# A change to a kernel

A Trainium2 kernel in Tile for eight cores. Each change is traced through the code before it is run; then its result is given, and at the end why.

## The inputs

From the reference program:

~~~python
kernel_name = 'mk_seq_postln_d1_jaxref_r4_7eecaf'
~~~

The reference program's inputs, by name, type and shape, before any split over the cores:

~~~text
L0_attn_x: bfloat16 [16, 512, 256]
L0_attn_qkv_w: bfloat16 [256, 768]
L0_attn_qkv_b: bfloat16 [768]
L0_attn_rq_w: bfloat16 [256, 64]
L0_attn_rq_b: bfloat16 [64]
L0_attn_rkv_w: bfloat16 [256, 128]
L0_attn_rkv_b: bfloat16 [128]
L0_attn_rout_w: bfloat16 [64, 256]
L0_attn_rout_b: bfloat16 [256]
L0_attn_out_w: bfloat16 [256, 256]
L0_attn_out_b: bfloat16 [256]
L0_attn_gl_w: bfloat16 [16, 1]
L0_attn_gr_w: bfloat16 [16, 1]
L0_ffn_w_up: bfloat16 [1024, 256]
L0_ffn_w_down: bfloat16 [256, 1024]
~~~

## The kernel

This version passes the check below. Parts that the changes do not touch are left out, as marked.

~~~python
import numpy as np
import ml_dtypes
from concourse import bass, mybir
from concourse.libnrt import ArmIdentity, get_dma_mask_from_physical
from concourse.kernels.custom_comms.operand import DstId, remote_transfer
BF = mybir.dt.bfloat16
F32 = mybir.dt.float32
ACTF = mybir.ActivationFunctionType
OP = mybir.AluOpType
AX = mybir.AxisListType
ENG = mybir.EngineType
FORCE = False
PIECES = [(0, 0, 256), (0, 256, 256)] + [(1, 128 * m, 128) for m in range(4)]
def input_shard_spec():
    return {"L0_attn_x": (("core_a", "core_b", "hbm"), None, None)}
def _consts():
    bf = ml_dtypes.bfloat16
    p = np.arange(128)
    a = p[:, None]
    r = p[None, :]
    c = {}
    c["ident"] = np.eye(128)
    c["pool"] = (a // 8 == np.arange(16)[None, :])
    c["own"] = a < r
    prev = (a >= r) & ~((a == 0) & (r == 0))
# ... lines 26 to 29 left out
    NEG = -1e30
# ... lines 31 to 33 left out
    lr = [np.tile(np.arange(64)[None, :] < (128 * n + a) // 8, (1, 2)) for n in range(4)]
# ... lines 35 to 46 left out
    misc = np.zeros((128, 8), np.float32)
# ... lines 48 to 53 left out
def _target(arm):
    base = arm.logical - arm.logical % 8
    for k in range(8):
        a = ArmIdentity(int(arm) // 8 * 8 + k, n=128)
        if a.logical == base:
            return a
    raise AssertionError
def _arrivals(arm):
    n = 0
    for k in range(8):
        a = int(arm) // 8 * 8 + k
        if a != int(arm):
            n += bin(get_dma_mask_from_physical(a, int(arm))).count("1")
    return n
def _bcast(ap, n, pos):
    l = [list(e) for e in ap.ap]
    l.insert(pos, [0, n])
    return bass.AP(ap.tensor, ap.offset, l)
def kernel(tc, ins, outs):
# ... lines 73 to 78 left out
    V, S, G, T = nc.vector, nc.scalar, nc.gpsimd, nc.tensor
    from contextlib import ExitStack
    with ExitStack() as es:
        cpool = es.enter_context(tc.sbuf_pool(name="cst", bufs=1))
        wk = es.enter_context(tc.sbuf_pool(name="wk", bufs=2))
        psS = es.enter_context(tc.psum_pool(name="psS", bufs=2))
        psA = es.enter_context(tc.psum_pool(name="psA", bufs=1))
        psG = es.enter_context(tc.psum_pool(name="psG", bufs=3))
        dpool = es.enter_context(tc.tile_pool(name="land", bufs=1, space=bass.MemoryType.DRAM))
        land = [dpool.tile([8, PIECES[i][2], 256], BF, name=f"ld{i}") for i in range(6)]
        ov = out.rearrange("(r b) s d -> b r s d", b=2)
        def ct(shape, dt, name):
            return cpool.tile(shape, dt, name=name)
# ... lines 92 to 103 left out
        def W(k, v):
            return cb[:, off[k][0]:off[k][1]]
# ... lines 106 to 114 left out
        S.activation(out=wrm[:, 0:1], in_=zz[:, 0:1], func=ACTF.Exp)
        wps = psA.tile([128, 512], F32, name="wps", tag="A")
# ... lines 117 to 149 left out
        misc = cf[:, 168:176]
# ... lines 151 to 166 left out
        for t in range(2):
            V.tensor_copy(out=kmk[0][t][:, :, 0:128], in_=_bcast(zz[:, 0:128], 8, 1))
        V.tensor_copy(out=kmk[1][0][:], in_=_bcast(zz[:], 8, 1))
        G.memset(rvb[:], 0.0)
        for jj in range(2):
# ... lines 172 to 184 left out
        def kmk_dma(b, t, q):
            for j in range(8):
                q[j % len(q)].dma_start(out=kmk[b][t][16 * j:16 * j + 16, j, 128:640], in_=kT[b][16 * j:16 * j + 16, t, :])
        def f_x(b):
            for k in range(2):
                px = psG.tile([128, 512], BF, name="px", tag="G")
                for m in range(4):
                    T.transpose(px[:, 128 * m:128 * m + 128], xt[:, b, m, 128 * k:128 * k + 128], ident)
                V.tensor_copy(out=xT[b][:, k, :], in_=px[:])
        def f_bias():
            pb = psG.tile([128, 8], BF, name="pbc", tag="G")
            T.transpose(pb[:], brow[:], ident[0:8, 0:8])
            V.tensor_copy(out=bc[:, 0:6], in_=pb[:, 0:6])
        def f_k(b, t, eng):
            pk = psG.tile([128, 512], F32, name="pk", tag="G")
            for k in range(2):
                T.matmul(pk[:], lhsT=wqkv[:, k, 256 + 128 * t:384 + 128 * t], rhs=xT[b][:, k, :], start=k == 0, stop=k == 1)
            if eng is S:
                S.activation(out=kT[b][:, t, :], in_=pk[:], func=ACTF.Identity, bias=bc[:, 2 + t:3 + t], scale=1.0)
            else:
                V.tensor_scalar(out=kT[b][:, t, :], in0=pk[:], scalar1=bc[:, 2 + t:3 + t], scalar2=None, op0=OP.add)
            if b == 1:
                kmk_dma(b, t, [nc.sync])
        def f_q(b, t):
            pq = psG.tile([128, 512], F32, name="pq", tag="G")
            for k in range(2):
                T.matmul(pq[:], lhsT=wqkv[:, k, 128 * t:128 * t + 128], rhs=xT[b][:, k, :], start=k == 0, stop=k == 1)
            V.tensor_scalar(out=qT[b][:, t, :], in0=pq[:], scalar1=bc[:, t:t + 1], scalar2=None, op0=OP.add)
        def f_mask(b, t):
            for j in (0, 5, 1, 6, 2, 7, 3, 4):
                if j >= 5:
                    S.activation(out=kmk[b][t][:, j, 128:640], in_=kT[b][:, t, :], func=ACTF.Copy, scale=km_mask[:, j:j + 1])
                else:
                    V.tensor_scalar(out=kmk[b][t][:, j, 128:640], in0=kT[b][:, t, :], scalar1=km_mask[:, j:j + 1], scalar2=None, op0=OP.mult)
        def f_v(b, ms):
            for m in ms:
                pv = psG.tile([128, 256], F32, name="pv", tag="G")
                for k in range(2):
                    T.matmul(pv[:], lhsT=xT[b][:, k, 128 * m:128 * m + 128], rhs=wqkv[:, k, 512:768], start=k == 0, stop=k == 1)
                vv = vF[b][:, 1 + m, :].rearrange("p (h e) -> p h e", e=17)[:, :, 0:16]
                V.tensor_tensor(out=vv, in0=pv[:].rearrange("p (h e) -> p h e", e=16), in1=bvr[:, 0:256].rearrange("p (h e) -> p h e", e=16), op=OP.add)
        def f_pool(b):
            pp = psG.tile([128, 2, 64], F32, name="pp", tag="G")
            for k in range(2):
                for m in range(4):
                    T.matmul(pp[:, k, 16 * m:16 * m + 16], lhsT=xt[:, b, m, 128 * k:128 * k + 128], rhs=poolm, start=True, stop=True)
            V.tensor_copy(out=plT[b][:].rearrange("p k (d l) -> p k d l", d=2), in_=_bcast(pp[:], 2, 2))
        def f_rq(b):
            pr = psG.tile([128, 512], F32, name="pr", tag="G")
            for k in range(2):
                T.matmul(pr[:], lhsT=wl[:, k, 0:128], rhs=xT[b][:, k, :], start=k == 0, stop=k == 1)
            V.tensor_scalar(out=rqT[:, b, :], in0=pr[:], scalar1=bc[:, 4:5], scalar2=None, op0=OP.add)
        def f_rk(b):
            prk = psG.tile([128, 128], F32, name="prk", tag="G")
            for k in range(2):
                T.matmul(prk[:, 0:64], lhsT=wl[:, k, 128:256], rhs=plT[b][:, k, 0:64], start=k == 0, stop=k == 1)
            for k in range(2):
                T.matmul(prk[:, 64:128], lhsT=plT[b][:, k, :], rhs=wl[:, k, 256:320], start=k == 0, stop=k == 1)
            V.tensor_scalar(out=rkT[:, b, :], in0=prk[:, 0:64], scalar1=0.125, scalar2=bc[:, 5:6], op0=OP.mult, op1=OP.add)
            for j in range(4):
                V.tensor_scalar(out=rkb[:, b, j // 2, 64 * (j % 2):64 * (j % 2) + 64], in0=rkT[:, b, :], scalar1=km_mask[:, j:j + 1], scalar2=None, op0=OP.mult)
            for jj in range(2):
                V.scalar_tensor_tensor(
                    out=rvb[64 * jj:64 * jj + 64, b, :, 17 * jj:17 * jj + 16],
                    in0=prk[64 * jj:64 * jj + 64, 64:128].rearrange("p (g j e) -> p g j e", j=2, e=16)[:, :, jj, :], scalar=0.125,
                    in1=bvr[64 * jj:64 * jj + 64, 256:320].rearrange("p (g j e) -> p g j e", j=2, e=16)[:, :, jj, :],
                    op0=OP.mult, op1=OP.add)
        def lat_scores(b):
            pls = []
            for p in range(2):
                pz = psG.tile([128, 512], F32, name="pz", tag="G")
                T.matmul(pz[:], lhsT=rkb[:, b, p, :], rhs=rqT[:, b, :], start=True, stop=True)
                pl = wk.tile([128, 512], BF, name=f"pl{p}")
                S.activation(out=pl[:], in_=pz[:], func=ACTF.Exp, scale=0.25)
                V.tensor_tensor(out=pl[:], in0=pl[:], in1=lm, op=OP.mult)
                pls.append(pl)
            return pls
        def scores(b, n, t, prev):
            ps = psS.tile([128, 1024], F32, name="ps", tag="S")
            c = 128 * n + (0 if prev else 128)
            for j in range(8):
                T.matmul(ps[:, 128 * j:128 * j + 128], lhsT=kmk[b][t][:, j, c:c + 128], rhs=qT[b][:, t, 128 * n:128 * n + 128], start=True, stop=True)
            pt = wk.tile([128, 1024], BF, name="pt", bufs=6)
            S.activation(out=pt[:], in_=ps[:], func=ACTF.Exp, bias=misc[:, 3:4], scale=0.25)
            pm = pt[:].rearrange("p (h r) -> p h r", h=8)
            if not prev and t == 1 and n in (0, 2, 3):
                G.affine_select(out=pm, in_=pm, pattern=[[0, 8], [1, 128]], base=-1, channel_multiplier=-1, compare_op=OP.is_ge, fill=0.0)
            elif prev:
                G.affine_select(out=pm, in_=pm, pattern=[[0, 8], [-128, 128]], base=-1, channel_multiplier=129, compare_op=OP.is_ge, fill=0.0)
            else:
                V.tensor_tensor(out=pm, in0=pm, in1=_bcast(own_m, 8, 1), op=OP.mult)
            return pt
        def av(b, n, t, tiles, pa):
            for j in range(8):
                h = 8 * t + j
                o = pa[:, 17 * h:17 * h + 17]
                if n > 0:
                    T.matmul(o, lhsT=tiles[1][:, 128 * j:128 * j + 128], rhs=vF[b][:, n, 17 * h:17 * h + 17], start=True, stop=False)
                T.matmul(o, lhsT=tiles[0][:, 128 * j:128 * j + 128], rhs=vF[b][:, 1 + n, 17 * h:17 * h + 17], start=n == 0, stop=True)
        def finish_block(b, n, pls, pa):
            for p in range(2):
                T.matmul(pa[:, 272 + 34 * p:306 + 34 * p], lhsT=pls[p][:, 128 * n:128 * n + 128], rhs=rvb[:, b, p, :], start=True, stop=True)
            hp = tc.high_priority(400)
            hp.__enter__()
            pav = pa[:, 0:340].rearrange("p (h e) -> p h e", e=17)
            dn = dens[:, 4 * b + n, :]
            V.tensor_tensor(out=dn, in0=pav[:, :, 16], in1=smask[:, n, :], op=OP.add)
            rc = wk.tile([128, 20], F32, name="rc")
            V.reciprocal(out=rc[:], in_=dn)
            V.tensor_tensor(out=lo[:, 4 * b + n, 0:320].rearrange("p (h e) -> p h e", e=16), in0=pav[:, :, 0:16], in1=_bcast(rc[:], 16, 2), op=OP.mult)
            hp.__exit__(None, None, None)
        pls = {}
        pend = []
        pas = {}
        def flush():
            b, n, t, tiles = pend.pop(0)
            if t == 0:
                pas[b, n] = psA.tile([128, 512], F32, name="pa", tag="A")
            av(b, n, t, tiles, pas[b, n])
            if t == 1:
                finish_block(b, n, pls[b], pas[b, n])
        def step(b, n, t, fl=1):
            tiles = [scores(b, n, t, False)]
            if n > 0:
                tiles.append(scores(b, n, t, True))
            pend.append((b, n, t, tiles))
            for _ in range(fl):
                flush()
        def flag(bs):
            w = 80 * len(bs)
            d = dens[:, 4 * bs[0]:4 * bs[0] + 4 * len(bs), :].rearrange("p m h -> p (m h)")
            hp = tc.high_priority(400)
            hp.__enter__()
            c1 = wk.tile([128, 160], BF, name="c1")
            V.tensor_scalar(out=c1[:, 0:w], in0=d, scalar1=1e-30, scalar2=None, op0=OP.is_ge)
            c2 = wk.tile([128, 160], BF, name="c2")
            V.scalar_tensor_tensor(out=c2[:, 0:w], in0=d, scalar=1e30, in1=c1[:, 0:w], op0=OP.is_le, op1=OP.mult)
            hp.__exit__(None, None, None)
            return c2, w
        def load_flag(c2, w):
            pf = psG.tile([1, 160], F32, name="pf", tag="G")
            T.matmul(pf[:, 0:w], lhsT=ones_b[:], rhs=c2[:, 0:w], start=True, stop=True)
            fi = wk.tile([1, 1], mybir.dt.int32, name="fi")
            with nc.allow_low_precision("exact count"):
                V.tensor_reduce(out=fi[:], in_=pf[:, 0:w], axis=AX.X, op=OP.add)
            return fi, 128 * w
        def safe_attention(b):
            rm = W("rm", 0).rearrange("p (n c) -> p n c", n=4)
            lrm = W("lrm", 0).rearrange("p (n c) -> p n c", n=4)
            with tc.For_i(0, 4, 1) as n:
                q0 = bass.ds(n * 128, 128)
                pa = psG.tile([128, 512], F32, name="spa", tag="G")
                for u in range(10):
                    lat = u >= 8
                    t, jp = u // 4, u % 4
                    w = 64 if lat else 256
                    ps = psG.tile([128, 2, w], F32, name="sps", tag="G")
                    if lat:
                        T.matmul(ps[:].rearrange("p a c -> p (a c)"), lhsT=rqT[:, b, q0], rhs=rkb[:, b, u - 8, :], start=True, stop=True)
                        madd = lrm[:, bass.ds(n, 1), :].rearrange("p o (a c) -> p (o a) c", a=2)
                    else:
                        for i in range(2):
                            T.matmul(ps[:, i, :], lhsT=qT[b][:, t, q0], rhs=kmk[b][t][:, 2 * jp + i, bass.ds(n * 128, 256)], start=True, stop=True)
                        madd = _bcast(rm[:, bass.ds(n, 1), :].rearrange("p o c -> p (o c)"), 2, 1)
                    sm = wk.tile([128, 2, w], F32, name=f"sm{w}", bufs=1)
                    V.scalar_tensor_tensor(out=sm[:], in0=ps[:], scalar=0.25, in1=madd, op0=OP.mult, op1=OP.add)
                    mx = wk.tile([128, 2], F32, name="mx", bufs=1)
                    V.tensor_reduce(out=mx[:], in_=sm[:], axis=AX.X, op=OP.max)
                    V.tensor_scalar(out=mx[:], in0=mx[:], scalar1=-1.0, scalar2=None, op0=OP.mult)
                    sp = wk.tile([128, 2, w], BF, name=f"sp{w}", bufs=1)
                    for i in range(2):
                        S.activation(out=sp[:, i, :], in_=sm[:, i, :], func=ACTF.Exp, bias=mx[:, i:i + 1], scale=1.0)
                    nt = w // 64
                    pt = psG.tile([128, 4, 128], BF, name="spt", tag="G")
# ... lines 359 to 362 left out
                    st = wk.tile([128, 4, 128], BF, name="sst", bufs=1)
                    V.tensor_copy(out=st[:, 0:nt, :], in_=pt[:, 0:nt, :])
                    if lat:
                        p = u - 8
                        T.matmul(pa[:, 272 + 34 * p:306 + 34 * p], lhsT=st[:, 0, :], rhs=rvb[:, b, p, :], start=True, stop=True)
                    else:
                        for i in range(2):
                            h = 8 * t + 2 * jp + i
                            for k in range(2):
                                T.matmul(pa[:, 17 * h:17 * h + 17], lhsT=st[:, 2 * i + k, :],
                                         rhs=vF[b][:, bass.ds(n + k, 1), 17 * h:17 * h + 17].rearrange("p o e -> p (o e)"), start=k == 0, stop=k == 1)
                pav = pa[:, 0:340].rearrange("p (h e) -> p h e", e=17)
                rc = wk.tile([128, 20], F32, name="src", bufs=1)
                V.reciprocal(out=rc[:], in_=pav[:, :, 16])
                V.tensor_tensor(out=rc[:], in0=rc[:], in1=nsmask[:, bass.ds(n, 1), :].rearrange("p o h -> p (o h)"), op=OP.mult)
                V.tensor_tensor(out=lo[:, bass.ds(n + 4 * b, 1), 0:320].rearrange("p o (h e) -> p (o h) e", e=16), in0=pav[:, :, 0:16], in1=_bcast(rc[:], 16, 2), op=OP.mult)
        def guard(bs, flagged, after=ACTF.Exp):
            fi, full = flagged
            r = nc.values_load(fi[0:1, 0:1], min_val=0, max_val=full)
            with tc.If(r < (1000000 if FORCE else full), preferred_fallthrough_block=False):
                for b in bs:
                    safe_attention(b)
                if after != ACTF.Exp:
                    S.activation(out=wrm[:, 1:2], in_=zz[:, 0:1], func=after)
        glb = ct([128, 128], BF, "glb")
        grb = ct([128, 128], BF, "grb")
        rwT = ct([128, 2, 128], BF, "rwT")
        RG = ct([128, 256], BF, "RG")
        RW = ct([128, 256], BF, "RW")
        nwr = ct([128, 256], BF, "nwr")
        woh = ct([128, 2, 256], BF, "woh")
        ones_b = ct([128, 1], BF, "onesb")
        V.memset(ones_b[:], 1.0)
        def gate_weights():
            pt_ = psG.tile([128, 260], BF, name="prt", tag="G")
# ... lines 398 to 401 left out
            V.tensor_copy(out=bc[:, 6:8], in_=pt_[:, 256:258])
            G.tensor_scalar(out=grb[:], in0=blk, scalar1=bc[:, 7:8], scalar2=None, op0=OP.mult)
            G.tensor_scalar(out=glb[:], in0=blk, scalar1=bc[:, 6:7], scalar2=None, op0=OP.mult)
            G.tensor_scalar(out=woh[:], in0=wo[:], scalar1=0.5, scalar2=None, op0=OP.mult)
            G.tensor_scalar(out=nwr[:], in0=wr[:], scalar1=-1.0, scalar2=None, op0=OP.mult)
            yield
            pg = psG.tile([128, 512], F32, name="pg", tag="G")
            for t in range(2):
# ... lines 410 to 412 left out
            V.tensor_copy(out=RG[:], in_=pg[:, 0:256])
            V.tensor_tensor(out=RW[:], in0=pg[:, 256:512], in1=obr[:], op=OP.add)
            yield
        wuT = ct([128, 2, 1024], BF, "wuT")
        wdT = ct([128, 8, 256], BF, "wdT")
        def ternary(src, which):
            sc = wk.tile([128, 2048], BF, name=f"sc{which}", bufs=1)
            ab = wk.tile([128, 1], F32, name="ab")
            S.activation(out=sc[:], in_=src[:], func=ACTF.Abs, accum_out=ab[:])
            yield
            pb = psG.tile([128, 1], F32, name="pb", tag="G")
            T.matmul(pb[:], lhsT=ones_f, rhs=ab[:], start=True, stop=True)
            th = wk.tile([128, 2], F32, name="th")
            V.tensor_scalar(out=th[:, 0:1], in0=pb[:], scalar1=0.5 / 262144.0, scalar2=None, op0=OP.mult)
            V.tensor_scalar(out=th[:, 1:2], in0=pb[:], scalar1=-0.5 / 262144.0, scalar2=None, op0=OP.mult)
            ng = wk.tile([128, 2048], BF, name=f"ng{which}", bufs=1)
            V.tensor_scalar(out=ng[:], in0=src[:], scalar1=th[:, 1:2], scalar2=None, op0=OP.is_lt)
            yield
            V.tensor_scalar(out=sc[:], in0=src[:], scalar1=th[:, 0:1], scalar2=None, op0=OP.is_gt)
            for c in range(4):
                G.tensor_tensor(out=ng[:, 512 * c:512 * c + 512], in0=sc[:, 512 * c:512 * c + 512], in1=ng[:, 512 * c:512 * c + 512], op=OP.subtract)
            yield
            yield
            for hf in range(2):
                pw = psG.tile([128, 1024], BF, name="pw", tag="G")
                if which == 0:
                    for ft in range(8):
                        T.transpose(pw[:, 128 * ft:128 * ft + 128], ng[:, 256 * ft + 128 * hf:256 * ft + 128 * hf + 128], ident)
                    V.tensor_copy(out=wuT[:, hf, :], in_=pw[:])
                else:
                    for f4 in range(4):
                        ft = 4 * hf + f4
                        for dt in range(2):
                            T.transpose(pw[:, 256 * f4 + 128 * dt:256 * f4 + 128 * dt + 128], ng[:, 1024 * dt + 128 * ft:1024 * dt + 128 * ft + 128], ident)
                    V.tensor_copy(out=wdT[:, 4 * hf:4 * hf + 4, :], in_=pw[:].rearrange("p (f d) -> p f d", f=4))
                yield
        xn = ct([128, 2, 4, 256], BF, "xn")
        xnT = [[ct([128, 2, 256], BF, f"xnT{b}{mp}") for mp in range(2)] for b in range(2)]
        t1s = ct([128, 8], F32, "t1s")
        e2s = ct([128, 8], F32, "e2s")
        def gate(b):
            for n in range(4):
                ptr = psG.tile([128, 384], BF, name="ptr", tag="G")
                for t in range(3):
                    T.transpose(ptr[:, 128 * t:128 * t + 128], lo[:, 4 * b + n, 128 * t:128 * t + 128], ident)
                V.tensor_copy(out=lT[b][:, :, 128 * n:128 * n + 128], in_=ptr[:].rearrange("p (t c) -> p t c", t=3))
                if n % 2:
                    yield
            for t in range(2):
                pz = psG.tile([128, 512], F32, name="pgz", tag="G")
                T.matmul(pz[:], lhsT=glb[:], rhs=lT[b][:, t, :], start=True, stop=False)
                T.matmul(pz[:], lhsT=RG[:, 128 * t:128 * t + 128], rhs=lT[b][:, 2, :], start=False, stop=True)
                th = wk.tile([128, 512], BF, name="gth")
                S.activation(out=th[:], in_=pz[:], func=ACTF.Tanh, scale=0.5)
                pr = psG.tile([128, 512], F32, name="pgr", tag="G")
                T.matmul(pr[:], lhsT=ident, rhs=lT[b][:, t, :], start=True, stop=False)
                T.matmul(pr[:], lhsT=nwr[:, 128 * t:128 * t + 128], rhs=lT[b][:, 2, :], start=False, stop=True)
                V.scalar_tensor_tensor(out=uT[b][:, t, :], in0=th[:], scalar=1.0, in1=pr[:], op0=OP.add, op1=OP.mult)
                yield
        def ln1(b, mp):
            hp = tc.high_priority(300)
            hp.__enter__()
            po = psG.tile([128, 2, 256], F32, name="po", tag="G")
            mv = wk.tile([128, 2, 2], F32, name="mv")
            c = slice(4 * b + 2 * mp, 4 * b + 2 * mp + 2)
            for i in range(2):
                m = 2 * mp + i
                sl = slice(128 * m, 128 * m + 128)
                for t in range(2):
                    T.matmul(po[:, i, :], lhsT=uT[b][:, t, sl], rhs=woh[:, t, :], start=t == 0, stop=False)
                T.matmul(po[:, i, :], lhsT=lT[b][:, 2, sl], rhs=RW[:], start=False, stop=False)
                for k in range(2):
                    T.matmul(po[:, i, 128 * k:128 * k + 128], lhsT=xT[b][:, k, sl], rhs=ident, start=False, stop=k == 1)
            for i in range(2):
                st = wk.tile([128, 6], F32, name="st")
                V.bn_stats(out=st[:], in_=po[:, i, :])
                V.bn_aggr(out=mv[:, i, :], in_=st[:])
            vv = wk.tile([128, 2, 2], F32, name="vv")
            V.tensor_tensor(out=vv[:], in0=_bcast(mv[:, :, 1], 2, 2), in1=_bcast(misc[:, 2:6:3], 2, 1), op=OP.add)
            rs = wk.tile([128, 2, 2], F32, name="rs")
            G.tensor_tensor(out=rs[:], in0=vv[:], in1=_bcast(misc[:, 0:2], 2, 1), op=OP.pow)
            t1 = t1s[:, c]
            V.tensor_tensor(out=t1, in0=rs[:, :, 0], in1=rs[:, :, 1], op=OP.mult)
            V.tensor_scalar(out=t1, in0=t1, scalar1=1e-8, scalar2=None, op0=OP.add)
            V.reciprocal(out=t1, in_=t1)
            s2 = wk.tile([128, 2], F32, name="s2")
            V.tensor_tensor(out=s2[:], in0=rs[:, :, 0], in1=t1, op=OP.mult)
            nb = wk.tile([128, 2], F32, name="nb")
            V.scalar_tensor_tensor(out=nb[:, 0:1], in0=mv[:, 0, 0:1], scalar=-1.0, in1=s2[:, 0:1], op0=OP.mult, op1=OP.mult)
            V.scalar_tensor_tensor(out=e2s[:, c], in0=t1, scalar=1e-5, in1=t1, op0=OP.mult, op1=OP.mult)
            if b == 0:
                V.tensor_scalar(out=xn[:, b, 2 * mp, :], in0=po[:, 0, :], scalar1=mv[:, 0, 0:1], scalar2=s2[:, 0:1], op0=OP.subtract, op1=OP.mult)
            else:
                S.activation(out=xn[:, b, 2 * mp, :], in_=po[:, 0, :], func=ACTF.Identity, bias=nb[:, 0:1], scale=s2[:, 0:1])
            V.tensor_scalar(out=xn[:, b, 2 * mp + 1, :], in0=po[:, 1, :], scalar1=mv[:, 1, 0:1], scalar2=s2[:, 1:2], op0=OP.subtract, op1=OP.mult)
            hp.__exit__(None, None, None)
            yield
        def xnorm_t(b, mp):
            xnp = psG.tile([128, 2, 2, 128], BF, name="xnp", tag="G")
            for i in range(2):
                for k in range(2):
                    T.transpose(xnp[:, k, i, :], xn[:, b, 2 * mp + i, 128 * k:128 * k + 128], ident)
            V.tensor_copy(out=xnT[b][mp][:].rearrange("p k (i c) -> p k i c", i=2), in_=xnp[:])
            yield
        hT = [[[ct([128, 4, 256], BF, f"hT{b}{mp}{q}") for q in range(2)] for mp in range(2)] for b in range(2)]
        h2 = [[[ct([128, 4, 256], BF, f"h2{b}{mp}{q}") for q in range(2)] for mp in range(2)] for b in range(2)]
        om = [ct([128, PIECES[i][2] // 128, 256], BF, f"om{i}") for i in range(6)]
        def up(b, mp):
            for q in range(2):
                ph = psS.tile([128, 4, 256], F32, name="ph", tag="S")
                for i in range(4):
                    ft = 4 * q + i
                    for k in range(2):
                        T.matmul(ph[:, i, :], lhsT=wuT[:, k, 128 * ft:128 * ft + 128], rhs=xnT[b][mp][:, k, :], start=k == 0, stop=k == 1)
                hh = hT[b][mp][q]
                S.activation(out=hh[:], in_=ph[:], func=ACTF.Gelu)
                eng = G if b == 0 and q == 0 else V
                eng.tensor_tensor(out=h2[b][mp][q][:], in0=hh[:], in1=hh[:], op=OP.mult)
                yield
        def down(b, mp):
            c = slice(4 * b + 2 * mp, 4 * b + 2 * mp + 2)
            pss = psG.tile([128, 2], F32, name="pss", tag="G")
            pds = psS.tile([128, 2, 512], F32, name="pds", tag="S")
            ri = wk.tile([128, 2], F32, name="ri")
            mv = wk.tile([128, 2, 2], F32, name="mw")
            y = wk.tile([128, 2, 256], F32, name="y")
            rs = wk.tile([128, 2], F32, name="rt")
            for mm in range(2):
                for ft in range(8):
                    T.matmul(pss[:, mm:mm + 1], lhsT=h2[b][mp][ft // 4][:, ft % 4, 128 * mm:128 * mm + 128], rhs=ones_b[:], start=ft == 0, stop=ft == 7)
            for i in range(2):
                sl = slice(128 * i, 128 * i + 128)
                for ft in range(8):
                    T.matmul(pds[:, i, 0:256], lhsT=hT[b][mp][ft // 4][:, ft % 4, sl], rhs=wdT[:, ft, :], start=ft == 0, stop=ft == 7)
            yield
            if b == 0:
                V.tensor_scalar(out=ri[:], in0=pss[:], scalar1=1.0 / 1024.0, scalar2=None, op0=OP.mult)
                G.tensor_tensor(out=ri[:], in0=ri[:], in1=_bcast(misc[:, 1], 2, 1), op=OP.pow)
            else:
                S.activation(out=ri[:], in_=pss[:], func=ACTF.Sqrt, scale=1.0 / 1024.0)
            V.tensor_scalar(out=ri[:], in0=ri[:], scalar1=1e-8, scalar2=None, op0=OP.add)
            V.reciprocal(out=ri[:], in_=ri[:])
            V.tensor_tensor(out=ri[:], in0=ri[:], in1=t1s[:, c], op=OP.mult)
            yield
            for i in range(2):
                m = 2 * mp + i
                V.scalar_tensor_tensor(out=y[:, i, :], in0=pds[:, i, 0:256], scalar=ri[:, i:i + 1], in1=xn[:, b, m, :], op0=OP.mult, op1=OP.add)
                st = wk.tile([128, 6], F32, name="su")
                V.bn_stats(out=st[:], in_=y[:, i, :])
                V.bn_aggr(out=mv[:, i, :], in_=st[:])
                if b == 1:
                    S.activation(out=rs[:, i:i + 1], in_=mv[:, i, 1:2], func=ACTF.Sqrt, bias=e2s[:, 4 * b + m:4 * b + m + 1], scale=1.0)
                    V.reciprocal(out=rs[:, i:i + 1], in_=rs[:, i:i + 1])
                    V.tensor_scalar(out=om[2 + m][:, 0, :], in0=y[:, i, :], scalar1=mv[:, i, 0:1], scalar2=rs[:, i:i + 1], op0=OP.subtract, op1=OP.mult)
            if b == 0:
                vv = wk.tile([128, 2], F32, name="vw")
                V.tensor_tensor(out=vv[:], in0=mv[:, :, 1], in1=e2s[:, c], op=OP.add)
                G.tensor_tensor(out=rs[:], in0=vv[:], in1=_bcast(misc[:, 0], 2, 1), op=OP.pow)
                for i in range(2):
                    V.tensor_scalar(out=om[mp][:, i, :], in0=y[:, i, :], scalar1=mv[:, i, 0:1], scalar2=rs[:, i:i + 1], op0=OP.subtract, op1=OP.mult)
            yield
        def send(cc, ids):
            for arm in tc.SwitchCoreId([ENG.Pool, ENG.SP], n=128):
                me = arm.logical % 8
                if me == 0:
                    if ids[0] == 0:
                        cc.wait_entry_barrier(synchronizes=[l[:] for l in land])
                    for i in ids:
                        cc.wait_inc(cc.sems[i], _arrivals(arm), acquire=[land[i][:]])
                    for i in ids:
                        b, o, w = PIECES[i]
                        nc.sync.dma_start(out=ov[b, 0, o:o + w, :].rearrange("(m p) d -> p m d", p=128), in_=om[i][:])
                        nc.sync.dma_start(out=ov[b, 1:8, o:o + w, :], in_=land[i][1:8])
                else:
                    tgt = _target(arm)
                    mask = get_dma_mask_from_physical(int(arm), int(tgt))
                    for i in ids:
                        cc.remote_dma_fused([remote_transfer(
                            dst_ids=[DstId(tgt.pa.rid, tgt.pa.pnc)], dma_engine_mask=mask,
                            remote_sem=cc.sems[i].sem, src=om[i][:],
                            dst=land[i][me].rearrange("(m p) d -> p m d", p=128))])
        def run(g, k=1000):
            for _ in range(k):
                if next(g, 0) == 0:
                    return
        def chain(*gs):
            for g in gs:
                yield from g
        def gap(k):
            for _ in range(k):
                yield
        def weave(main, fill, k):
            while next(main, 0) != 0:
                run(fill, k)
            run(fill)
        es.enter_context(tc.manual_schedule(engines={ENG.PE, ENG.Activation}))
        t0, t1_ = ternary(wun, 0), ternary(wdn, 1)
        gw = gate_weights()
        f_x(0)
# ... lines 612 to 616 left out
        f_q(0, 1)
        step(0, 0, 0, 0)
        f_mask(0, 1)
        f_v(0, range(2))
        step(0, 0, 1, 0)
        f_v(0, range(2, 4))
        f_pool(0)
        f_rq(0)
        step(0, 1, 0, 0)
        f_rk(0)
        f_x(1)
        step(0, 1, 1)
        pls[0] = lat_scores(0)
        f_k(1, 0, V)
        step(0, 2, 0)
        run(t0, 1)
        f_k(1, 1, V)
        f_q(1, 0)
        step(0, 2, 1, 2)
        f_q(1, 1)
        f_v(1, range(1))
        run(t0, 1)
        step(0, 3, 0)
        f_v(1, range(1, 4))
        f_pool(1)
        run(t0, 1)
        run(t1_, 1)
        step(0, 3, 1)
        f_rq(1)
        f_rk(1)
        run(gw, 1)
        step(1, 0, 0)
        run(t1_, 1)
        step(1, 0, 1)
        pls[1] = lat_scores(1)
        run(gw)
        run(t1_, 1)
        f0 = load_flag(*flag([0]))
        step(1, 1, 0)
        run(t0)
        guard([0], f0)
        step(1, 1, 1)
        g0 = gate(0)
        run(g0, 2)
        step(1, 2, 0)
        run(g0, 1)
        step(1, 2, 1)
        run(g0)
        step(1, 3, 0)
        run(ln1(0, 0))
        step(1, 3, 1)
        run(ln1(0, 1))
        run(t1_)
        flush()
        run(xnorm_t(0, 0))
        u = up(0, 0)
        run(u, 1)
        flush()
        f1 = flag([1])
        with tc.collective(replica_groups=[list(range(8))], shared_outs=[l[:] for l in land], sems=6) as cc:
            run(xnorm_t(0, 1))
            f1 = load_flag(*f1)
            run(u)
            guard([1], f1, ACTF.Gelu)
            g1 = gate(1)
            run(g1, 2)
            u = up(0, 1)
            run(u, 1)
            run(g1, 1)
            run(u)
            run(g1)
            d0, d1 = down(0, 0), down(0, 1)
            run(d0, 1)
            run(ln1(1, 0))
            run(ln1(1, 1))
            run(d1, 1)
            run(d0)
            send(cc, [0])
            run(d1)
            send(cc, [1])
            for mp in range(2):
                run(xnorm_t(1, mp))
                run(up(1, mp))
            d0, d1 = down(1, 0), down(1, 1)
            run(d0, 1)
            run(d1, 1)
            run(d0)
            run(d1)
            send(cc, [2, 3, 4, 5])
~~~

## The check

Each version is built for the chip and then run in the instruction-level simulator with its race detector on. The run must end, and the outputs must be finite and agree with the reference within bounds. A version can fail by a data race, a semaphore race, a deadlock, NaN or inf, wrong values, a read of memory that it has not written, or a refusal by the build. The simulator fills memory that was never written with NaN and refuses most reads of bytes that still belong to an earlier tile. Tile gives a tile its slot at its first write; tiles of one tag take their slots in the order in which the code first writes them, while other ready work may be reordered; a deadlock over slots is found when the kernel is built.

## Change 1, to the kernel above

~~~diff
--- before.py
+++ after.py
@@ -267,7 +267,7 @@
             pt = wk.tile([128, 1024], BF, name="pt", bufs=6)
             S.activation(out=pt[:], in_=ps[:], func=ACTF.Exp, bias=misc[:, 3:4], scale=0.25)
             pm = pt[:].rearrange("p (h r) -> p h r", h=8)
-            if not prev and t == 1 and n in (0, 2, 3):
+            if not prev and t == 1 and (n in (0, 2) or n == 3 and b == 0):
                 G.affine_select(out=pm, in_=pm, pattern=[[0, 8], [1, 128]], base=-1, channel_multiplier=-1, compare_op=OP.is_ge, fill=0.0)
             elif prev:
                 G.affine_select(out=pm, in_=pm, pattern=[[0, 8], [-128, 128]], base=-1, channel_multiplier=129, compare_op=OP.is_ge, fill=0.0)
@@ -289,11 +289,13 @@
             pav = pa[:, 0:340].rearrange("p (h e) -> p h e", e=17)
             dn = dens[:, 4 * b + n, :]
             V.tensor_tensor(out=dn, in0=pav[:, :, 16], in1=smask[:, n, :], op=OP.add)
+            if n == 3:
+                flags[b] = flag([b])
             rc = wk.tile([128, 20], F32, name="rc")
             V.reciprocal(out=rc[:], in_=dn)
             V.tensor_tensor(out=lo[:, 4 * b + n, 0:320].rearrange("p (h e) -> p h e", e=16), in0=pav[:, :, 0:16], in1=_bcast(rc[:], 16, 2), op=OP.mult)
             hp.__exit__(None, None, None)
-        pls = {}
+        pls, flags = {}, {}
         pend = []
         pas = {}
         def flush():
@@ -313,13 +315,10 @@
         def flag(bs):
             w = 80 * len(bs)
             d = dens[:, 4 * bs[0]:4 * bs[0] + 4 * len(bs), :].rearrange("p m h -> p (m h)")
-            hp = tc.high_priority(400)
-            hp.__enter__()
             c1 = wk.tile([128, 160], BF, name="c1")
             V.tensor_scalar(out=c1[:, 0:w], in0=d, scalar1=1e-30, scalar2=None, op0=OP.is_ge)
             c2 = wk.tile([128, 160], BF, name="c2")
             V.scalar_tensor_tensor(out=c2[:, 0:w], in0=d, scalar=1e30, in1=c1[:, 0:w], op0=OP.is_le, op1=OP.mult)
-            hp.__exit__(None, None, None)
             return c2, w
         def load_flag(c2, w):
             pf = psG.tile([1, 160], F32, name="pf", tag="G")
@@ -470,8 +469,6 @@
                 V.scalar_tensor_tensor(out=uT[b][:, t, :], in0=th[:], scalar=1.0, in1=pr[:], op0=OP.add, op1=OP.mult)
                 yield
         def ln1(b, mp):
-            hp = tc.high_priority(300)
-            hp.__enter__()
             po = psG.tile([128, 2, 256], F32, name="po", tag="G")
             mv = wk.tile([128, 2, 2], F32, name="mv")
             c = slice(4 * b + 2 * mp, 4 * b + 2 * mp + 2)
@@ -491,6 +488,7 @@
             V.tensor_tensor(out=vv[:], in0=_bcast(mv[:, :, 1], 2, 2), in1=_bcast(misc[:, 2:6:3], 2, 1), op=OP.add)
             rs = wk.tile([128, 2, 2], F32, name="rs")
             G.tensor_tensor(out=rs[:], in0=vv[:], in1=_bcast(misc[:, 0:2], 2, 1), op=OP.pow)
+            yield
             t1 = t1s[:, c]
             V.tensor_tensor(out=t1, in0=rs[:, :, 0], in1=rs[:, :, 1], op=OP.mult)
             V.tensor_scalar(out=t1, in0=t1, scalar1=1e-8, scalar2=None, op0=OP.add)
@@ -505,7 +503,6 @@
             else:
                 S.activation(out=xn[:, b, 2 * mp, :], in_=po[:, 0, :], func=ACTF.Identity, bias=nb[:, 0:1], scale=s2[:, 0:1])
             V.tensor_scalar(out=xn[:, b, 2 * mp + 1, :], in0=po[:, 1, :], scalar1=mv[:, 1, 0:1], scalar2=s2[:, 1:2], op0=OP.subtract, op1=OP.mult)
-            hp.__exit__(None, None, None)
             yield
         def xnorm_t(b, mp):
             xnp = psG.tile([128, 2, 2, 128], BF, name="xnp", tag="G")
@@ -515,62 +512,80 @@
             V.tensor_copy(out=xnT[b][mp][:].rearrange("p k (i c) -> p k i c", i=2), in_=xnp[:])
             yield
         hT = [[[ct([128, 4, 256], BF, f"hT{b}{mp}{q}") for q in range(2)] for mp in range(2)] for b in range(2)]
-        h2 = [[[ct([128, 4, 256], BF, f"h2{b}{mp}{q}") for q in range(2)] for mp in range(2)] for b in range(2)]
+        h2 = [[[ct([128, 4, 256], BF, f"h2{mp}{q}") for q in range(2)] for mp in range(2)]] * 2
         om = [ct([128, PIECES[i][2] // 128, 256], BF, f"om{i}") for i in range(6)]
-        def up(b, mp):
-            for q in range(2):
-                ph = psS.tile([128, 4, 256], F32, name="ph", tag="S")
-                for i in range(4):
-                    ft = 4 * q + i
-                    for k in range(2):
-                        T.matmul(ph[:, i, :], lhsT=wuT[:, k, 128 * ft:128 * ft + 128], rhs=xnT[b][mp][:, k, :], start=k == 0, stop=k == 1)
-                hh = hT[b][mp][q]
-                S.activation(out=hh[:], in_=ph[:], func=ACTF.Gelu)
-                eng = G if b == 0 and q == 0 else V
-                eng.tensor_tensor(out=h2[b][mp][q][:], in0=hh[:], in1=hh[:], op=OP.mult)
-                yield
-        def down(b, mp):
-            c = slice(4 * b + 2 * mp, 4 * b + 2 * mp + 2)
-            pss = psG.tile([128, 2], F32, name="pss", tag="G")
-            pds = psS.tile([128, 2, 512], F32, name="pds", tag="S")
-            ri = wk.tile([128, 2], F32, name="ri")
-            mv = wk.tile([128, 2, 2], F32, name="mw")
-            y = wk.tile([128, 2, 256], F32, name="y")
-            rs = wk.tile([128, 2], F32, name="rt")
+        def up(b, mp, q):
+            ph = psS.tile([128, 4, 256], F32, name="ph", tag="S")
+            for i in range(4):
+                ft = 4 * q + i
+                for k in range(2):
+                    T.matmul(ph[:, i, :], lhsT=wuT[:, k, 128 * ft:128 * ft + 128], rhs=xnT[b][mp][:, k, :], start=k == 0, stop=k == 1)
+            S.activation(out=hT[b][mp][q][:], in_=ph[:], func=ACTF.Gelu)
+        def square(b, mp, q, eng):
+            hh = hT[b][mp][q]
+            eng.tensor_tensor(out=h2[b][mp][q][:], in0=hh[:], in1=hh[:], op=OP.mult)
+        pss_t, pds_t, ri_t, y_t, mv_t, rs_t = {}, {}, {}, {}, {}, {}
+        def down_mm(b, mp):
+            if (b, 0) not in pss_t or b == 1:
+                pss_t[b, mp] = psG.tile([128, 4], F32, name="pss", tag="G")
+            pss = pss_t[b, mp if b == 1 else 0]
+            pds = pds_t[b, mp] = (psA.tile([128, 2, 256], F32, name="pda", tag="A") if mp == 0 else
+                                  psS.tile([128, 2, 512], F32, name="pds", tag="S"))
             for mm in range(2):
+                cc_ = mm + (2 * mp if b == 0 else 0)
                 for ft in range(8):
-                    T.matmul(pss[:, mm:mm + 1], lhsT=h2[b][mp][ft // 4][:, ft % 4, 128 * mm:128 * mm + 128], rhs=ones_b[:], start=ft == 0, stop=ft == 7)
+                    T.matmul(pss[:, cc_:cc_ + 1], lhsT=h2[b][mp][ft // 4][:, ft % 4, 128 * mm:128 * mm + 128], rhs=ones_b[:], start=ft == 0, stop=ft == 7)
             for i in range(2):
                 sl = slice(128 * i, 128 * i + 128)
                 for ft in range(8):
                     T.matmul(pds[:, i, 0:256], lhsT=hT[b][mp][ft // 4][:, ft % 4, sl], rhs=wdT[:, ft, :], start=ft == 0, stop=ft == 7)
-            yield
+        def ln2_root(b, mp):
+            n = 4 if b == 0 else 2
+            ri = ri_t[b, mp] = wk.tile([128, n], F32, name=f"ri{n}")
             if b == 0:
-                V.tensor_scalar(out=ri[:], in0=pss[:], scalar1=1.0 / 1024.0, scalar2=None, op0=OP.mult)
-                G.tensor_tensor(out=ri[:], in0=ri[:], in1=_bcast(misc[:, 1], 2, 1), op=OP.pow)
+                V.tensor_scalar(out=ri[:], in0=pss_t[b, mp][:, 0:n], scalar1=1.0 / 1024.0, scalar2=None, op0=OP.mult)
+                G.tensor_tensor(out=ri[:], in0=ri[:], in1=_bcast(misc[:, 1], n, 1), op=OP.pow)
             else:
-                S.activation(out=ri[:], in_=pss[:], func=ACTF.Sqrt, scale=1.0 / 1024.0)
+                S.activation(out=ri[:], in_=pss_t[b, mp][:, 0:n], func=ACTF.Sqrt, scale=1.0 / 1024.0)
+            y_t[b] = y_t.get(b) or wk.tile([128, 4, 256], F32, name=f"y{b}", bufs=1)
+            mv_t[b, mp] = wk.tile([128, n, 2], F32, name=f"mw{n}")
+            rs_t[b, mp] = wk.tile([128, n], F32, name=f"rt{n}")
+        def ln2_recip(b, mp):
+            n = 4 if b == 0 else 2
+            ri = ri_t[b, mp]
             V.tensor_scalar(out=ri[:], in0=ri[:], scalar1=1e-8, scalar2=None, op0=OP.add)
             V.reciprocal(out=ri[:], in_=ri[:])
-            V.tensor_tensor(out=ri[:], in0=ri[:], in1=t1s[:, c], op=OP.mult)
-            yield
-            for i in range(2):
-                m = 2 * mp + i
-                V.scalar_tensor_tensor(out=y[:, i, :], in0=pds[:, i, 0:256], scalar=ri[:, i:i + 1], in1=xn[:, b, m, :], op0=OP.mult, op1=OP.add)
+            V.tensor_tensor(out=ri[:], in0=ri[:], in1=t1s[:, 4 * b + 2 * mp:4 * b + 2 * mp + n], op=OP.mult)
+        def ln2_y(b, m):
+            mp = m // 2 if b == 1 else 0
+            i = m - 2 * mp
+            y = y_t[b][:, m, :]
+            V.scalar_tensor_tensor(out=y, in0=pds_t[b, m // 2][:, m % 2, 0:256], scalar=ri_t[b, mp][:, i:i + 1], in1=xn[:, b, m, :], op0=OP.mult, op1=OP.add)
+            if b == 1:
                 st = wk.tile([128, 6], F32, name="su")
-                V.bn_stats(out=st[:], in_=y[:, i, :])
-                V.bn_aggr(out=mv[:, i, :], in_=st[:])
-                if b == 1:
-                    S.activation(out=rs[:, i:i + 1], in_=mv[:, i, 1:2], func=ACTF.Sqrt, bias=e2s[:, 4 * b + m:4 * b + m + 1], scale=1.0)
-                    V.reciprocal(out=rs[:, i:i + 1], in_=rs[:, i:i + 1])
-                    V.tensor_scalar(out=om[2 + m][:, 0, :], in0=y[:, i, :], scalar1=mv[:, i, 0:1], scalar2=rs[:, i:i + 1], op0=OP.subtract, op1=OP.mult)
-            if b == 0:
-                vv = wk.tile([128, 2], F32, name="vw")
-                V.tensor_tensor(out=vv[:], in0=mv[:, :, 1], in1=e2s[:, c], op=OP.add)
-                G.tensor_tensor(out=rs[:], in0=vv[:], in1=_bcast(misc[:, 0], 2, 1), op=OP.pow)
-                for i in range(2):
-                    V.tensor_scalar(out=om[mp][:, i, :], in0=y[:, i, :], scalar1=mv[:, i, 0:1], scalar2=rs[:, i:i + 1], op0=OP.subtract, op1=OP.mult)
-            yield
+                V.bn_stats(out=st[:], in_=y)
+                V.bn_aggr(out=mv_t[b, mp][:, i, :], in_=st[:])
+        def ln2_st(b):
+            st = wk.tile([128, 4, 6], F32, name="su4")
+            for m in range(4):
+                V.bn_stats(out=st[:, m, :], in_=y_t[b][:, m, :])
+            for m in range(4):
+                V.bn_aggr(out=mv_t[b, 0][:, m, :], in_=st[:, m, :])
+        def ln2_rstd(b):
+            vv = wk.tile([128, 4], F32, name="vw")
+            V.tensor_tensor(out=vv[:], in0=mv_t[b, 0][:, :, 1], in1=e2s[:, 4 * b:4 * b + 4], op=OP.add)
+            G.tensor_tensor(out=rs_t[b, 0][:], in0=vv[:], in1=_bcast(misc[:, 0], 4, 1), op=OP.pow)
+        def ln2_sqrt(b, m):
+            i = m % 2
+            S.activation(out=rs_t[b, m // 2][:, i:i + 1], in_=mv_t[b, m // 2][:, i, 1:2], func=ACTF.Sqrt, bias=e2s[:, 4 * b + m:4 * b + m + 1], scale=1.0)
+        def ln2_out(b, m):
+            mp = m // 2 if b == 1 else 0
+            i = m - 2 * mp
+            rs = rs_t[b, mp]
+            if b == 1:
+                V.reciprocal(out=rs[:, i:i + 1], in_=rs[:, i:i + 1])
+            o = om[2 + m][:, 0, :] if b == 1 else om[m // 2][:, m % 2, :]
+            V.tensor_scalar(out=o, in0=y_t[b][:, m, :], scalar1=mv_t[b, mp][:, i, 0:1], scalar2=rs[:, i:i + 1], op0=OP.subtract, op1=OP.mult)
         def send(cc, ids):
             for arm in tc.SwitchCoreId([ENG.Pool, ENG.SP], n=128):
                 me = arm.logical % 8
@@ -651,7 +666,7 @@
         pls[1] = lat_scores(1)
         run(gw)
         run(t1_, 1)
-        f0 = load_flag(*flag([0]))
+        f0 = load_flag(*flags[0])
         step(1, 1, 0)
         run(t0)
         guard([0], f0)
@@ -659,47 +674,80 @@
         g0 = gate(0)
         run(g0, 2)
         step(1, 2, 0)
+        run(t1_, 1)
         run(g0, 1)
         step(1, 2, 1)
+        run(t1_)
         run(g0)
-        step(1, 3, 0)
-        run(ln1(0, 0))
-        step(1, 3, 1)
-        run(ln1(0, 1))
-        run(t1_)
-        flush()
-        run(xnorm_t(0, 0))
-        u = up(0, 0)
-        run(u, 1)
-        flush()
-        f1 = flag([1])
+        l00, l01, l10, l11 = [ln1(b, mp) for b in range(2) for mp in range(2)]
+        with tc.manual_schedule(engines={ENG.PE, ENG.Activation, ENG.DVE, ENG.Pool}):
+            step(1, 3, 0)
+            run(l00, 1)
+            step(1, 3, 1)
+            run(l00)
+            run(l01, 1)
+            flush()
+            run(xnorm_t(0, 0))
+            up(0, 0, 0)
+            flush()
+            run(l01)
+            f1 = load_flag(*flags[1])
+            run(xnorm_t(0, 1))
+            up(0, 0, 1)
+            square(0, 0, 0, G)
         with tc.collective(replica_groups=[list(range(8))], shared_outs=[l[:] for l in land], sems=6) as cc:
-            run(xnorm_t(0, 1))
-            f1 = load_flag(*f1)
-            run(u)
             guard([1], f1, ACTF.Gelu)
-            g1 = gate(1)
-            run(g1, 2)
-            u = up(0, 1)
-            run(u, 1)
-            run(g1, 1)
-            run(u)
-            run(g1)
-            d0, d1 = down(0, 0), down(0, 1)
-            run(d0, 1)
-            run(ln1(1, 0))
-            run(ln1(1, 1))
-            run(d1, 1)
-            run(d0)
-            send(cc, [0])
-            run(d1)
-            send(cc, [1])
-            for mp in range(2):
-                run(xnorm_t(1, mp))
-                run(up(1, mp))
-            d0, d1 = down(1, 0), down(1, 1)
-            run(d0, 1)
-            run(d1, 1)
-            run(d0)
-            run(d1)
+            with tc.manual_schedule(engines={ENG.PE, ENG.Activation, ENG.DVE, ENG.Pool}):
+                square(0, 0, 1, G)
+                g1 = gate(1)
+                run(g1, 2)
+                up(0, 1, 0)
+                square(0, 1, 0, G)
+                run(g1)
+                up(0, 1, 1)
+                run(l10, 1)
+                run(l11, 1)
+                square(0, 1, 1, V)
+                down_mm(0, 0)
+                run(l10)
+                run(l11)
+                down_mm(0, 1)
+                run(xnorm_t(1, 0))
+                ln2_root(0, 0)
+                up(1, 0, 0)
+                ln2_recip(0, 0)
+                for m in range(4):
+                    ln2_y(0, m)
+                run(xnorm_t(1, 1))
+                up(1, 0, 1)
+                square(1, 0, 0, V)
+                ln2_st(0)
+                square(1, 0, 1, V)
+                up(1, 1, 0)
+                ln2_rstd(0)
+                up(1, 1, 1)
+                square(1, 1, 0, V)
+                down_mm(1, 0)
+                square(1, 1, 1, V)
+                for m in range(4):
+                    ln2_out(0, m)
+            send(cc, [0, 1])
+            with tc.manual_schedule(engines={ENG.PE, ENG.Activation, ENG.DVE, ENG.Pool}):
+                down_mm(1, 1)
+                ln2_root(1, 0)
+                ln2_recip(1, 0)
+                ln2_y(1, 0)
+                ln2_sqrt(1, 0)
+                ln2_y(1, 1)
+                ln2_sqrt(1, 1)
+                ln2_out(1, 0)
+                ln2_root(1, 1)
+                ln2_recip(1, 1)
+                ln2_out(1, 1)
+                ln2_y(1, 2)
+                ln2_sqrt(1, 2)
+                ln2_y(1, 3)
+                ln2_sqrt(1, 3)
+                ln2_out(1, 2)
+                ln2_out(1, 3)
             send(cc, [2, 3, 4, 5])
~~~

### Trace

1. The diff, hunk by hunk.
 - `scores`: own mask for b=1, n=3, t=1 moves from Pool to DVE.
 - `finish_block`: at n=3 it stores `flags[b] = flag([b])`; `flags` is a new dict.
 - `flag`, `ln1`: priority contexts removed; `ln1` gains a `yield` after the Pool `pow`.
 - `h2`: one set of four tiles serves both b (`* 2`).
 - `up` is split by q, and `square` is separate.
 - `down` becomes `down_mm`, `ln2_root`, `ln2_recip`, `ln2_y`, `ln2_st`, `ln2_rstd`, `ln2_sqrt`, `ln2_out`. For mp=0, `pds` moves to psA tag A; b=0 shares one `pss` [128,4].
 - Driver: `flags[...]` replaces `flag([...])`, `t1_` runs earlier, three `manual_schedule` windows add DVE and Pool, and pieces 0 and 1 go in one `send`.

2. Mask. Does the DVE branch compute the same mask? The removed select keeps r - a - 1 >= 0, so a < r; `c["own"] = a < r` is the same. The lines cutting `own_m` out are left out, but this branch already used it for t=0.

3. Are `flags[0]` and `flags[1]` set before use? The first three steps push without flushing, and step(0,1,1) flushes one, leaving three pending. step(0,2,0) flushes (0,0,1). step(0,2,1,2) flushes two, leaving (0,2,0),(0,2,1). From there each step flushes the entry two back, so step(1,0,1) flushes (0,3,1) and sets `flags[0]`; `load_flag(*flags[0])` follows. Later, step(1,3,0) flushes (1,2,0), step(1,3,1) flushes (1,2,1), and the two bare flushes take (1,3,0) and (1,3,1). `load_flag(*flags[1])` follows the second. At the call, `dens` rows 4b to 4b+2 come from earlier blocks and row 4b+3 from the line just above. Set in both cases.

4. `ternary` for `wdn`. Three segments run before the gate, as earlier. The new `run(t1_, 1)` takes the empty fourth, and `run(t1_)` both transposing halves. `wdT` is complete before `down_mm(0, 0)`.

5. `ln1` halves. Can two open generators overwrite each other? l10 and l11 hold `mv`, `vv`, `rs` and `po` together. The wk names have two slots, and psG three. `s2` and `nb` are allocated only in the second half. l00 and l01 never have both first halves open. Each xnorm_t(b, mp) comes after its generator's remaining run, so `xn` is written.

6. psG tag G (3 slots) under fixed engine order. Window 1: po00 is finished by `run(l00)` before po01; then xnp00, with po01 held; `run(l01)` frees po01; then pf and xnp01. Window 2: four ptr, then pgz and pgr twice, each read by lines just after it. Then po10, po11 and pss fill all three slots. Does the next G tile wait on something behind it? It is xnp10, and `run(l10)`, `run(l11)` release both po tiles before it. The second `down_mm(0, 1)` creates no pss, because `(0, 0)` is in the dict and b is 0. After xnp10, `ln2_root(0, 0)` frees pss; xnp11, pss10 and pss11 find slots. No cycle.

7. psA tag A, one slot. pda is [128,2,256] F32: 2048 bytes, one bank. For b=0 it follows pa of (1,3), last read in `finish_block`. The b=1 pda is written by `down_mm(1, 0)`, after `ln2_y(0, 0)` and `ln2_y(0, 1)` on DVE. Those need `ri`, from `down_mm(0, 1)` and the Pool `pow`, all earlier in the code. The slot turns over.

8. psS tag S, two slots. The order is ph(0,1,0), ph(0,1,1), pds(0,1), ph(1,0,0), ph(1,0,1), ph(1,1,0), ph(1,1,1), pds(1,1). Gelus free the first two for the next two. pds(0,1) stays until `ln2_y(0, 3)`, and ph(1,0,1) comes after that line in code. Even with one slot held, ph(1,0,0) is freed by its own Gelu. Bank total: 4+1+3 = 8, as before.

9. Shared pss bank. Does a later start flag destroy earlier columns? For b=0 the columns are 0,1 at mp=0 and 2,3 at mp=1. By the Trainium skill's PSUM page, a first matmul clears written bits over the bank but keeps the data. Each column's eight matmuls close before the next column starts, so no open sum loses its bits; the completed values stay. pda's halves close one after the other too. DVE reads pss only after all four columns, so no read shares the bank with a later write.

10. Shared `h2`. Does b=1 overwrite squares that b=0 still needs? `h2[0]` and `h2[1]` are the same list, so Tile sees the same tiles. `square(1, 0, 0, V)` and `square(1, 0, 1, V)` follow `down_mm(0, 0)`; the (1,1,q) pair follows `down_mm(0, 1)`. The write-after-read edges point forward. Reading direction: `down_mm(1, 0)` follows both (1,0,q) squares, and `down_mm(1, 1)` comes in the next window. The squares of (0,0,q) run on Pool, with SBUF operands only.

11. `ln2` indices. b=0: n=4, so `t1s[:, 0:4]`, `e2s[:, 0:4]`, and `ln2_y` m=0..3 uses `pds_t[0, 0]` halves 0,1 and `pds_t[0, 1]` halves 0,1. `ln2_out` m=0,1 fills om[0], m=2,3 fills om[1]. b=1: m=3 gives mp=1, i=1, `t1s[:, 6:8]`, `e2s` column 7 and om[5]. `ln2_st` writes all four stats before aggregating; `ln2_rstd` and `ln2_out` come later. `ln2_y` takes one PSUM input beside SBUF `xn`, and Pool's `pow` reads SBUF `ri` or `vv`, never PSUM.

12. `y_t[b] = y_t.get(b) or wk.tile(...)`. Could the second call for b=1 replace y1 while `ln2_out(1, 1)` still needs it? A stored tile object is ordinarily truthy, and nothing printed gives it another truth value, so y1 is kept. `mw2`, `rt2` and `ri2` have two buffers for the two mp.

13. Space. Dropping four h2 tiles of 2048 bytes returns 8 KiB per partition; y grows from 4 to 8 KiB. The small tiles do not consume the difference.

14. `send(cc, [0, 1])`. Does core 0 wait for something that depends on it? Senders take only the non-zero branch and read om[0], om[1], both complete. The entry barrier is still taken once, since `ids[0] == 0`, and each wait uses its own `cc.sems[i]`. The multi-piece loop is the one already used for [2, 3, 4, 5].

15. Window edges. `guard([1], ...)` stands outside the added windows, after `fi` is reduced and before `gate(1)` reads `lo`. No G tile is needed across the guard: xnp01 and pf have their readers before it. The final window's ACT and DVE orders agree: each `ln2_sqrt` follows its `ln2_y` and precedes its `ln2_out`.

16. Weighing. No fault was found. The riskiest access is the reuse of `h2` for b=1, closed by `down_mm(0, 0)` and `down_mm(0, 1)` preceding the matching squares; next is the single psA slot, closed by `ln2_y(0, 1)` preceding `down_mm(1, 0)`. What remains is the builder's acceptance of nested manual windows, on which the printed lines raise no objection. The forecast is a pass.

Verdict before the run: it passes the check (chance of passing: 82 in 100).

### Result

The version passed the check.

## Why change 1 passed

A near version deadlocked:

~~~text
concourse.bass_interp.DeadlockException: Deadlock detected!
Tile ph_2002 (needed by I-2003, InstMatmult from kernel.py::522) is waiting for a slot of tag 'S' of pool 'psS' (bufs=2); all of that tag's slots are held by pds_1904, pds_1957.
If the tiles on a line above must be live at the same time, raise bufs= for their tag or give some of them another tag.
Core 0, ins I-2004, InstMatmult from kernel.py::522 deadlocked waiting for instruction I-2003, InstMatmult from kernel.py::522 to start in instruction I-2004
Core 0, ins I-2005, InstMatmult from kernel.py::522 deadlocked waiting for instruction I-2004, InstMatmult from kernel.py::522 to start in instruction I-2005
[cut]
~~~

From that version to this one:

~~~diff
--- before.py
+++ after.py
@@ -530,5 +530,6 @@
                 pss_t[b, mp] = psG.tile([128, 4], F32, name="pss", tag="G")
             pss = pss_t[b, mp if b == 1 else 0]
-            pds = pds_t[b, mp] = psS.tile([128, 2, 512], F32, name="pds", tag="S")
+            pds = pds_t[b, mp] = (psA.tile([128, 2, 256], F32, name="pda", tag="A") if mp == 0 else
+                                  psS.tile([128, 2, 512], F32, name="pds", tag="S"))
             for mm in range(2):
                 cc_ = mm + (2 * mp if b == 0 else 0)
@@ -561,7 +562,14 @@
             y = y_t[b][:, m, :]
             V.scalar_tensor_tensor(out=y, in0=pds_t[b, m // 2][:, m % 2, 0:256], scalar=ri_t[b, mp][:, i:i + 1], in1=xn[:, b, m, :], op0=OP.mult, op1=OP.add)
-            st = wk.tile([128, 6], F32, name="su")
-            V.bn_stats(out=st[:], in_=y)
-            V.bn_aggr(out=mv_t[b, mp][:, i, :], in_=st[:])
+            if b == 1:
+                st = wk.tile([128, 6], F32, name="su")
+                V.bn_stats(out=st[:], in_=y)
+                V.bn_aggr(out=mv_t[b, mp][:, i, :], in_=st[:])
+        def ln2_st(b):
+            st = wk.tile([128, 4, 6], F32, name="su4")
+            for m in range(4):
+                V.bn_stats(out=st[:, m, :], in_=y_t[b][:, m, :])
+            for m in range(4):
+                V.bn_aggr(out=mv_t[b, 0][:, m, :], in_=st[:, m, :])
         def ln2_rstd(b):
             vv = wk.tile([128, 4], F32, name="vw")
@@ -708,14 +716,13 @@
                 ln2_root(0, 0)
                 up(1, 0, 0)
+                ln2_recip(0, 0)
+                for m in range(4):
+                    ln2_y(0, m)
                 run(xnorm_t(1, 1))
-                ln2_recip(0, 0)
                 up(1, 0, 1)
                 square(1, 0, 0, V)
-                ln2_y(0, 0)
-                ln2_y(0, 1)
+                ln2_st(0)
                 square(1, 0, 1, V)
                 up(1, 1, 0)
-                ln2_y(0, 2)
-                ln2_y(0, 3)
                 ln2_rstd(0)
                 up(1, 1, 1)
~~~

The place most likely to break is tag `S`, which has two slots, under the window that fixes the order of PE, Activation, DVE and Pool.

In the near version both `down_mm(0, 0)` and `down_mm(0, 1)` took their `pds` from that tag. The message says that `ph_2002` waits while `pds_1904` and `pds_1957` hold all the slots; the waiting tile is likely that of `up(1, 0, 0)`. Only `ln2_y` empties a `pds`. There, `ln2_y(0, 0)` stood on DVE behind the copy of `run(xnorm_t(1, 1))`, whose transposes stand on PE behind `up(1, 0, 0)`, and behind `square(1, 0, 0, V)`, which needs that same tile's Gelu. The wait therefore closes on itself. The rule comes from the message: a tile waits until a slot of its tag is free.

Two edits in the passing version each cut this ring. The line `psA.tile([128, 2, 256], F32, name="pda", tag="A") if mp == 0` leaves one `S` slot for `ph`, which its own Gelu frees. And `ln2_recip(0, 0)` with the four `ln2_y(0, m)` now precede `run(xnorm_t(1, 1))`, so the remaining `pds` drains without needing a later PE instruction. Either edit alone would likely suffice (not run). The single `A` slot also turns over, because `ln2_y(0, 0)` and `ln2_y(0, 1)` precede `down_mm(1, 0)`.

On a chip. No chip run of this version is shown, and a pass in the simulator leaves that open.

The trace in hindsight. Step 8 decided it: it listed the `S` tiles in order, with one `pds` for each b, Gelus freeing the first three `ph`, and `ph(1,0,1)` after `ln2_y(0, 3)`. It did not follow the DVE copy and the squares, where the near version's ring closed, and step 16 ranked `h2` and the `A` slot as the riskiest instead.

False: step 5, "l10 and l11 hold `mv`, `vv`, `rs` and `po` together". The last read of `vv` is the Pool `pow`, before the new `yield`, so `mv`, `rs` and `po` are what stay held.

Step 2 rested partly on the left-out cut of `own_m`, and step 12 on a guess about the truth value of a tile. The result settles for this check that `y_t.get(b) or` and the nested manual windows are accepted.

To carry over. When an engine order is fixed by hand, list the tiles of each PSUM tag against the slots, and check that the instruction that empties a held tile does not stand, on its own engine, behind work that needs the waiting tile.
